# A change to a kernel

A Trainium2 kernel in raw Bass. Each change is traced through the code before it is run; then its result is given, and at the end why.

## The inputs

From the reference program:

~~~python
kernel_name = 'mk_gnn_ffn_d2_gnn_r8_2027c5'
~~~

The reference program's inputs, by name, type and shape:

~~~text
x: float32 [1250, 512]
src: int32 [41250]
dst: int32 [41250]
L0_gnn_wc: float32 [512, 512]
L0_gnn_wn: float32 [512, 512]
L0_gnn_bias: float32 [512]
L0_ffn_ln_g: float32 [512]
L0_ffn_ln_b: float32 [512]
L0_ffn_Wq: float32 [512, 512]
L0_ffn_Wk: float32 [512, 512]
L0_ffn_Wv: float32 [512, 512]
L0_ffn_Wo: float32 [512, 512]
L0_ffn_qn_g: float32 [64]
L0_ffn_kn_g: float32 [64]
L0_ffn_gate_W: float32 [512, 8]
L0_ffn_gate_b: float32 [8]
L0_ffn_W1: float32 [8, 512, 256]
L0_ffn_b1: float32 [8, 256]
L0_ffn_W2: float32 [8, 256, 512]
L0_ffn_b2: float32 [8, 512]
L1_gnn_W_self: float32 [512, 512]
L1_gnn_W_neigh: float32 [512, 512]
L1_gnn_bias: float32 [512]
L1_gnn_gamma: float32 [512]
L1_gnn_beta: float32 [512]
L1_ffn_pos_w: float32 [512, 1, 3]
L1_ffn_pos_b: float32 [512]
L1_ffn_qkv_w: float32 [1536, 512]
L1_ffn_qkv_b: float32 [1536]
L1_ffn_wo_w: float32 [512, 512]
L1_ffn_wo_b: float32 [512]
~~~

## The kernel

This version passes the check below. Parts that the changes do not touch are left out, as marked.

~~~python
from contextlib import ExitStack
import concourse.bass as bass
from concourse import mybir
F32 = mybir.dt.float32
F16 = mybir.dt.float16
I32 = mybir.dt.int32
ALU = mybir.AluOpType
ACT = mybir.ActivationFunctionType
AX_X = mybir.AxisListType.X
P = 128
N = 1250
NT = (N + P - 1) // P
NP = NT * P
TAIL = N - (NT - 1) * P
D = 512
KD = D // P
H = 8
DH = D // H
HP = H // 2
NE = 41250
# ... lines 21 to 30 left out
TAKEN = -3e38
CH = 320
NCH = NP // CH
BANK = 512
def pieces(n, most=BANK):
    return [(a, min(most, n - a)) for a in range(0, n, most)]
class Stage:
    def __init__(self, nc, m, ctx, name):
        m.stages += 1
        self.nc, self.ctx, self.name = nc, ctx, f"{name}{m.stages}"
    def signals(self, names):
        return [self.ctx.enter_context(self.nc.semaphore(f"{self.name}_{n}")) for n in names.split()]
    def sb(self, name, shape, dt=F32):
        return self.ctx.enter_context(self.nc.sbuf_tensor(f"{self.name}_{name}", shape, dt))
    def psum(self, name, shape):
        return self.ctx.enter_context(self.nc.psum_tensor(f"{self.name}_{name}", shape, F32))
# ... lines 47 to 52 left out
        block = ctx.enter_context(nc.Block())
        @block.sync
        def _(sp):
            x = io["x"]
            sp.wait_ge(s_zeroed, 1)
            sp.dma_start(m.X[0:TAIL, NT - 1, :], x[(NT - 1) * P:N, :]).then_inc(s_nodes, 16)
            for a in (0, 3, 6):
                sp.dma_start(m.X[:, a:a + 3, :], x[a * P:(a + 3) * P, :].rearrange("(t p) d -> p t d", p=P)
                             ).then_inc(s_nodes, 16)
            sp.wait_ge(s_nodes, 64)
        @block.scalar
        def _(act):
            for vec, name in ((m.bias0, "L0_gnn_bias"), (m.bias1, "L1_gnn_bias"), (m.gamma1, "L1_gnn_gamma"),
                              (m.beta1, "L1_gnn_beta"), (m.wo_b, "L1_ffn_wo_b")):
                act.dma_start(vec[:, :], io[name].rearrange("(a d) -> a d", a=1).broadcast_to([P, D])
                              ).then_inc(s_small, 16)
            act.dma_start(m.v_b[:, :], io["L1_ffn_qkv_b"][2 * D:3 * D].rearrange("(a d) -> a d", a=1)
                          .broadcast_to([P, D])).then_inc(s_small, 16)
            act.wait_ge(s_small, 96)
# ... lines 72 to 92 left out
        def _(dve):
            dve.memset(m.X[:, NT - 1, :], 0.0).then_inc(s_zeroed, 1)
            dve.wait_ge(s_made, 12)
            dve.tensor_copy(m.ruler[:, :], ruler_i[:, :])
            dve.tensor_copy(m.ident16[:, :], m.identf[:, :])
            for t in range(NT):
                if t == 0:
                    dve.wait_ge(s_nodes, 64)
                dve.bn_stats(m.stats[:, t, :], m.X[:, t, :])
# ... lines 102 to 104 left out
        (s_step, s_root) = s.signals(
            "step root")
        tmp = s.sb("tmp", [P, 3, NT])
        block = ctx.enter_context(nc.Block())
        @block.scalar
        def _(act):
            act.wait_ge(s_step, NT)
            act.activation(tmp[:, 0, :], m.mv[:, :, 1], ACT.Sqrt, bias=m.eps[:, 0:1]).then_inc(s_root, 1)
            if twice:
                act.wait_ge(s_step, NT + 3)
                act.activation(tmp[:, 2, :], tmp[:, 1, :], ACT.Sqrt, bias=m.eps[:, 0:1]).then_inc(s_root, 1)
# ... lines 116 to 135 left out
def count_edges(nc, m, io):
    with ExitStack() as ctx:
# ... lines 138 to 159 left out
        block = ctx.enter_context(nc.Block())
        full = NE // P
        rest = NE - full * P
# ... lines 163 to 165 left out
        def _(sp):
            sp.wait_ge(s_blank, 1)
            for n, name in enumerate(("src", "dst")):
                e = io[name]
                for g in range(EG):
                    rows = min(P, full - g * P)
                    sp.dma_start(raw[0:rows, n, g, :], e[g * P * P:(g * P + rows) * P].rearrange(
                        "(t p) -> t p", p=P)).then_inc(s_edges, 16)
                sp.dma_start(raw[last_p:last_p + 1, n, last_g, 0:rest], e[full * P:NE].rearrange(
                    "(a p) -> a p", a=1)).then_inc(s_edges, 16)
        @block.gpsimd
        def _(pool):
            pool.iota(tile_i[:, :], [[P, EG]], base=0, channel_multiplier=1).then_inc(s_tiles, 1)
# ... lines 179 to 288 left out
        def _(act):
            for opened in (s_drained, s_kept):
                act.sem_inc(opened, 1)
            with act.Fori(0, NT) as j:
                act.wait_ge(s_closed, j + 1)
                act.activation(m.A[:, bass.ds(j, 1), :], ps_a[:, 0:NP], ACT.Copy,
                               accum_out=m.deg_d[:, bass.ds(j, 1)]).then_inc(s_drained, 1)
            with act.Fori(0, NT) as j:
                act.wait_ge(s_flipped, j + 1)
                act.activation(m.AT[:, bass.ds(j, 1), :], ps_a[:, 0:NP], ACT.Copy,
                               accum_out=m.deg_s[:, bass.ds(j, 1)]).then_inc(s_kept, 1)
# ... lines 300 to 304 left out
        block = ctx.enter_context(nc.Block())
        @block.scalar
        def _(act):
            for t in range(NT):
                act.activation(xn[:, t, :], m.X[:, t, :], ACT.Identity, bias=m.shift[:, t:t + 1],
                               scale=m.scale[:, t:t + 1]).then_inc(s_rows, 1)
        @block.vector
        def _(dve):
            for t in range(NT):
                dve.wait_ge(s_rows, t + 1)
                dve.tensor_copy(hi[:, t, :], xn[:, t, :]).then_inc(s_high, 1)
        @block.gpsimd
        def _(pool):
            for t in range(NT):
                pool.wait_ge(s_high, t + 1)
                pool.tensor_tensor(lo[:, t, :], xn[:, t, :], hi[:, t, :], ALU.subtract)
# ... lines 321 to 326 left out
        block = ctx.enter_context(nc.Block())
        @block.tensor
        def _(pe):
            with pe.Fori(0, NCH) as c:
                for f in range(KD):
                    pe.wait_ge(s_kept_a if f % 2 else s_kept_v, 2 * c + 1)
                    for t in range(NT):
                        for part in (hi, lo):
                            mm = pe.matmul(ps[:, f, 0:CH], part[:, t, f * P:(f + 1) * P],
                                           adj[:, t, bass.ts(c, CH)],
                                           start=(t == 0 and part is hi), stop=(t == NT - 1 and part is lo))
                    mm.then_inc(s_summed, 1)
        @block.vector
        def _(dve):
            for opened in (s_kept_v,):
                dve.sem_inc(opened, 1)
            with dve.Fori(0, NCH) as c:
                for f in (0, 2):
                    dve.wait_ge(s_summed, KD * c + f + 1)
                    dve.tensor_copy(agg[:, f, bass.ts(c, CH)], ps[:, f, 0:CH]).then_inc(s_kept_v, 1)
        @block.scalar
        def _(act):
            for opened in (s_kept_a,):
                act.sem_inc(opened, 1)
            with act.Fori(0, NCH) as c:
                for f in (1, 3):
                    act.wait_ge(s_summed, KD * c + f + 1)
                    act.copy(agg[:, f, bass.ts(c, CH)], ps[:, f, 0:CH]).then_inc(s_kept_a, 1)
def graph_rows(nc, m, xn, agg, w_own, w_near, deg, bias, affine=None):
    with ExitStack() as ctx:
# ... lines 357 to 366 left out
        sc = s.sb("sc", [P, 2, 3])
        inv = s.sb("inv", [P, NT])
        ps_t = s.psum("ps_t", [P, 2, KD, P])
        ps_n = s.psum("ps_n", [P, 2, BANK])
        ps_o = s.psum("ps_o", [P, 2, BANK])
        block = ctx.enter_context(nc.Block())
        @block.gpsimd
        def _(pool):
            with pool.Fori(0, NT // 2) as i:
                for u in range(2):
                    pool.wait_ge(s_free_t, 2 * i + 1)
                    pool.tensor_copy(xs[:, u, :], xn[:, bass.ds(2 * i + u, 1), :]).then_inc(s_rows_in, 1)
        @block.scalar
        def _(act):
            with act.Fori(0, NT // 2) as i:
                for u in range(2):
                    t = 2 * i + u
                    act.wait_ge(s_near_done, 2 * i + 1)
                    act.copy(near[:, u, :, :], agg[:, :, bass.ts(t, P)]).then_inc(s_near_in, 1)
                    if affine:
                        act.wait_ge(s_step, 9 * t + 4)
                        act.activation(sc[:, u, 0:1], mv[:, u, 1:2], ACT.Sqrt, bias=m.eps[:, 0:1]
                                       ).then_inc(s_root, 1)
# ... lines 390 to 413 left out
        def _(dve):
# ... lines 415 to 426 left out
            with dve.Fori(0, NT // 2) as i:
                for u in range(2):
# ... lines 429 to 440 left out
                    if affine:
# ... lines 442 to 448 left out
                        dve.tensor_scalar(hs, hs, mv[:, u, 0:1], sc[:, u, 1:2],
                                          ALU.subtract, ALU.mult).then_inc(s_step, 1)
                        dve.wait_ge(s_step, c * t + 6)
                        dve.tensor_tensor(hs, hs, affine[0][:, :], ALU.mult).then_inc(s_step, 1)
                        dve.wait_ge(s_step, c * t + 7)
                        dve.tensor_tensor(hs, hs, affine[1][:, :], ALU.add).then_inc(s_step, 1)
                        dve.wait_ge(s_step, c * t + 8)
                    dve.tensor_tensor(x_t, x_t, hsum[:, u:u + 1, :], ALU.add).then_inc(s_step, 1)
                    dve.wait_ge(s_step, c * t + c)
                    dve.bn_stats(m.stats[:, bass.ds(t, 1), :], x_t).then_inc(s_free_ps, 1)
def turn_weights(nc, m, raws, outs):
    with ExitStack() as ctx:
        s = Stage(nc, m, ctx, "tw")
        (s_turned, s_kept) = s.signals(
            "turned kept")
        ps = s.psum("ps", [P, 2, KD, P])
        block = ctx.enter_context(nc.Block())
        work = [(raw, out, b) for raw, out in zip(raws, outs) for b in range(raw.shape[1])]
        @block.tensor
        def _(pe):
            for n, (raw, out, b) in enumerate(work):
                if n >= 2:
                    pe.wait_ge(s_kept, n - 1)
                for k in range(KD):
                    mm = pe.transpose(ps[:, n % 2, k, :], raw[:, b, k * P:(k + 1) * P], m.identf[:, :])
                mm.then_inc(s_turned, 1)
        @block.vector
        def _(dve):
            for n, (raw, out, b) in enumerate(work):
                dve.wait_ge(s_turned, n + 1)
                dve.tensor_copy(out[:, :, b * P:(b + 1) * P], ps[:, n % 2, :, :]).then_inc(s_kept, 1)
def causal_qkv(nc, m, io, QO, KT, V):
    with ExitStack() as ctx:
# ... lines 482 to 495 left out
        ps_t = s.psum("ps_t", [P, 2, KD, P])
        ps_q = s.psum("ps_q", [P, 2, BANK])
        ps_v = s.psum("ps_v", [P, BANK])
        ps_r = s.psum("ps_r", [P, 2, KD, P])
        block = ctx.enter_context(nc.Block())
# ... lines 501 to 512 left out
        def _(act):
            for opened in (s_v_kept, s_q_kept, s_k_kept, s_root):
                act.sem_inc(opened, 1)
            act.wait_ge(s_wts, 16 * 9)
            act.wait_ge(s_gained, 1)
            with act.Fori(0, NT // 2) as i:
                for u in range(2):
                    t = 2 * i + u
                    act.wait_ge(s_turned, 2 * i + 1)
                    act.activation(hn[:, u, :], m.X[:, bass.ds(t, 1), :], ACT.Identity,
                                   bias=m.shift[:, bass.ds(t, 1)], scale=m.scale[:, bass.ds(t, 1)]
                                   ).then_inc(s_rows, 1)
                    for n, done in enumerate((s_q_ps, s_k_ps)):
                        act.wait_ge(done, t + 1)
# ... lines 527 to 533 stand in the diff
                    act.activation(QO[:, :, bass.ts(t, P)], ps_r[:, 0, :, :], ACT.Copy,
                                   scale=gains[:, 2 * KD:2 * KD + 1]).then_inc(s_q_kept, 1)
                    act.wait_ge(s_qk_turned, 2 * t + 3)
                    act.activation(KT[:, :, bass.ts(t, P)], ps_r[:, 1, :, :], ACT.Copy,
                                   scale=gains[:, 2 * KD + 1:2 * KD + 2]).then_inc(s_k_kept, 1)
        @block.vector
        def _(dve):
            for opened in (s_summed, s_cols, s_step):
                dve.sem_inc(opened, 1)
            dve.wait_ge(s_wts, 16 * 9)
            dve.tensor_scalar(gains[:, 2 * KD + 1:2 * KD + 2], gains[:, 2 * KD + 1:2 * KD + 2], float(DH) ** 0.5,
                              None, ALU.mult).then_inc(s_gained, 1)
            with dve.Fori(0, NT // 2) as i:
                for u in range(2):
                    t = 2 * i + u
                    dve.wait_ge(s_turned, t + 2)
# ... lines 550 to 554 left out
                    for n in range(2):
# ... lines 556 to 558 left out
                        dve.tensor_reduce(ss[:, 0, n, :], sq[:, n, :].rearrange("p (h d) -> p h d", h=H),
                                          AX_X, ALU.add).then_inc(s_summed, 1)
                    dve.wait_ge(s_root, t + 2)
                    dve.reciprocal(ss[:, 2, :, :], ss[:, 1, :, :]).then_inc(s_step, 1)
                    dve.wait_ge(s_step, 3 * t + 2)
                    for n in range(2):
                        dve.wait_ge(s_qk_turned, 2 * t + n + 1)
                        dve.tensor_tensor(qn[:, n, :].rearrange("p (h d) -> p h d", h=H),
# ... lines 567 to 572 stand in the diff
                pe.sem_inc(opened, 1)
            pe.wait_ge(s_wts, 16 * 9)
            with pe.Fori(0, NT // 2) as i:
                for u in range(2):
                    t = 2 * i + u
                    pe.wait_ge(s_rows, t + 1)
                    pe.wait_ge(s_cols, 2 * i + 1)
                    for k in range(KD):
                        mm = pe.transpose(ps_t[:, u, k, :], hn[:, u, k * P:(k + 1) * P], m.identf[:, :])
                    mm.then_inc(s_turned, 1)
                    pe.wait_ge(s_cols, t + 2)
                    pe.wait_ge(s_step, 3 * t + 1)
                    for w, ps, done in ((wq, ps_q[:, 0, :], s_q_ps), (wk, ps_q[:, 1, :], s_k_ps),
                                        (wv, ps_v[:, :], s_v_ps)):
                        if w is wv:
                            pe.wait_ge(s_v_kept, t + 1)
                        for k in range(KD):
                            mm = pe.matmul(ps, ht[:, u, k, :], w[:, k, :], start=(k == 0), stop=(k == KD - 1))
                        mm.then_inc(done, 1)
                    for n, kept in enumerate((s_q_kept, s_k_kept)):
                        pe.wait_ge(s_step, 3 * t + 2 + n + 1)
                        pe.wait_ge(kept, t + 1)
# ... lines 595 to 773 stand in the diff
        (s_small, s_w2, s_rows, s_turned, s_cols, s_y_ps, s_y_kept, s_logits, s_expd, s_step, s_gate,
         s_gate_t, s_gate_row, s_spread, s_hid, s_gelu, s_mixed, s_out, s_added) = s.signals(
            "small w2 rows turned cols y_ps y_kept logits expd step gate gate_t gate_row "
            "spread hid gelu mixed out added")
        wo = s.sb("wo", [P, KD, D])
# ... lines 779 to 781 left out
        b2 = s.sb("b2", [EX, D])
# ... lines 783 to 788 left out
        ps_t = s.psum("ps_t", [P, KD, P])
# ... lines 790 to 794 left out
        block = ctx.enter_context(nc.Block())
        QB = FB // 4
        @block.sync
        def _(sp):
            sp.dma_start(wo[:, :, :], io["L0_ffn_Wo"].rearrange("(k p) n -> p k n", p=P)).then_inc(s_small, 16)
            sp.dma_start(gw[:, :, :], io["L0_ffn_gate_W"].rearrange("(k p) e -> p k e", p=P)).then_inc(s_small, 16)
            sp.dma_start(gb[:, :], io["L0_ffn_gate_b"].rearrange("(a e) -> a e", a=1)).then_inc(s_small, 16)
            sp.dma_start(b1[:, :], io["L0_ffn_b1"].rearrange("e (b p) -> p (e b)", p=P)).then_inc(s_small, 16)
            sp.dma_start(b2[:, :], io["L0_ffn_b2"]).then_inc(s_small, 16)
            weights2(sp, s_w2)
            sp.wait_ge(s_small, 80)
        @block.gpsimd
        def _(pool):
            with pool.Fori(0, NT // 2) as i:
                for u in range(2):
                    t = 2 * i + u
                    pool.wait_ge(s_turned, 2 * i + 1)
                    pool.tensor_copy(os_[:, u, :, :], QO[:, :, bass.ts(t, P)]).then_inc(s_rows, 1)
        @block.tensor
        def _(pe):
            for opened in (s_turned, s_out, s_y_ps, s_gate_t):
                pe.sem_inc(opened, 1)
# ... lines 817 to 819 left out
            with pe.Fori(0, NT // 2) as i:
                for u in range(2):
# ... lines 822 to 826 left out
                    mm.then_inc(s_turned, 1)
# ... lines 828 to 848 left out
                    pe.transpose(ps_g[0:EX, P:2 * P], g[:, 3, :], m.identf[:, :]).then_inc(s_gate_t, 1)
# ... lines 850 to 862 left out
        def _(act):
# ... lines 864 to 866 left out
            with act.Fori(0, NT // 2) as i:
                for u in range(2):
# ... lines 869 to 872 left out
                    act.activation(g[:, 0, :], ps_g[:, 0:EX], ACT.Exp, bias=g[:, 1, 0:1],
                                   accum_out=g[:, 1, 1:2]).then_inc(s_expd, 1)
                    act.wait_ge(s_out, t + 1)
                    for q in range(QB):
                        act.wait_ge(s_hid, QB * t + q + 1)
                        for b in range(4):
                            f = 4 * q + b
                            act.activation(hid[:, f, :], ps_h[:, q % 2, b, :], ACT.Gelu_apprx_tanh,
                                           bias=b1[:, f:f + 1]).then_inc(s_gelu, 1)
        @block.vector
        def _(dve):
            for opened in (s_cols, s_gate_row, s_added):
                dve.sem_inc(opened, 1)
            with dve.Fori(0, NT // 2) as i:
                for u in range(2):
# ... lines 888 to 911 left out
                    dve.tensor_tensor(x_t, x_t, ps_x[:, :].unsqueeze(1), ALU.add).then_inc(s_added, 1)
                    dve.wait_ge(s_added, t + 2)
                    dve.bn_stats(m.stats[:, bass.ds(t, 1), :], x_t).then_inc(s_step, 1)
def conv_cols(nc, m, io, ct):
    with ExitStack() as ctx:
        s = Stage(nc, m, ctx, "cv")
        (s_small, s_rows, s_turned, s_cols, s_edge, s_mid, s_step) = s.signals(
            "small rows turned cols edge mid step")
# ... lines 920 to 922 left out
        ps_t = s.psum("ps_t", [P, 2, KD, P])
        block = ctx.enter_context(nc.Block())
        @block.sync
        def _(sp):
            sp.dma_start(taps[:, :, 0:3], io["L1_ffn_pos_w"].rearrange("(k p) a c -> p k (a c)", p=P)
                         ).then_inc(s_small, 16)
            sp.dma_start(taps[:, :, 3:4], io["L1_ffn_pos_b"].rearrange("(k p a) -> p k a", p=P, a=1)
                         ).then_inc(s_small, 16)
            sp.wait_ge(s_small, 32)
        @block.tensor
        def _(pe):
            for opened in (s_turned,):
                pe.sem_inc(opened, 1)
            with pe.Fori(0, NT // 2) as i:
                for u in range(2):
# ... lines 938 to 941 left out
                    mm.then_inc(s_turned, 1)
        @block.scalar
        def _(act):
            with act.Fori(0, NT // 2) as i:
                for u in range(2):
                    t = 2 * i + u
                    act.wait_ge(s_turned, 2 * i + 1)
                    act.activation(zn[:, u, :], m.X[:, bass.ds(t, 1), :], ACT.Identity,
                                   bias=m.shift[:, bass.ds(t, 1)], scale=m.scale[:, bass.ds(t, 1)]
# ... lines 951 to 953 left out
            for k in range(KD):
                act.activation(ct[:, k, :], z[:, k, 1:NP + 1], ACT.Identity, scale=taps[:, k, 1:2],
                               bias=taps[:, k, 3:4]).then_inc(s_mid, 1)
        @block.vector
        def _(dve):
            for opened in (s_cols,):
                dve.sem_inc(opened, 1)
            with dve.Fori(0, NT // 2) as i:
                for u in range(2):
                    t = 2 * i + u
                    dve.wait_ge(s_turned, t + 2)
                    dve.tensor_copy(z[:, :, bass.ds(t * P + 1, P)], ps_t[:, u, :, :]).then_inc(s_cols, 1)
            dve.wait_ge(s_cols, NT + 1)
            dve.memset(z[:, :, 0:1], 0.0).then_inc(s_edge, 1)
            dve.memset(z[:, :, N + 1:NP + 2], 0.0).then_inc(s_edge, 1)
            dve.wait_ge(s_edge, 2)
            dve.wait_ge(s_small, 32)
            for k in range(KD):
                dve.wait_ge(s_mid, k + 1)
                for n, tap in enumerate((0, 2)):
                    dve.scalar_tensor_tensor(out=ct[:, k, :], in0=z[:, k, tap:tap + NP], scalar=taps[:, k, tap:tap + 1],
                                             in1=ct[:, k, :], op0=ALU.mult, op1=ALU.add).then_inc(s_step, 1)
                    dve.wait_ge(s_step, 3 * k + n + 1)
                dve.tensor_tensor(ct[:, k, :], ct[:, k, :], z[:, k, 1:NP + 1], ALU.add).then_inc(s_step, 1)
def top_qkv(nc, m, io, ct, wt, QO, KT, V):
    with ExitStack() as ctx:
        s = Stage(nc, m, ctx, "tq")
        (s_small, s_projected, s_kept, s_cut, s_v_ps, s_v_kept) = s.signals(
            "small projected kept cut v_ps v_kept")
        qb = s.sb("qb", [P, 2 * KD])
        cs = s.sb("cs", [P, 2, KD, P])
        ps = s.psum("ps", [P, 4, BANK])
        ps_v = s.psum("ps_v", [P, 2, BANK])
        block = ctx.enter_context(nc.Block())
        scale = float(D) ** -0.5
        @block.sync
# ... lines 990 to 995 stand in the diff
                pe.sem_inc(opened, 1)
            with pe.Fori(0, NCH) as c:
                for f in range(2 * KD):
                    pe.wait_ge(s_kept, 2 * KD * c + max(f - 3, 0) + 1)
                    for k in range(KD):
                        mm = pe.matmul(ps[:, f % 4, 0:CH], wt[:, k, f * P:(f + 1) * P], ct[:, k, bass.ts(c, CH)],
                                       start=(k == 0), stop=(k == KD - 1))
                    mm.then_inc(s_projected, 1)
            with pe.Fori(0, NT // 2) as i:
                for u in range(2):
                    t = 2 * i + u
                    pe.wait_ge(s_cut, t + 1)
                    pe.wait_ge(s_v_kept, 2 * i + 1)
# ... lines 1009 to 1013 left out
        def _(act):
            with act.Fori(0, NT // 2) as i:
                for u in range(2):
                    t = 2 * i + u
                    act.wait_ge(s_v_ps, 2 * i + 1)
                    act.copy(cs[:, u, :, :], ct[:, :, bass.ts(t, P)]).then_inc(s_cut, 1)
        @block.vector
        def _(dve):
            for opened in (s_kept, s_v_kept):
                dve.sem_inc(opened, 1)
            dve.wait_ge(s_small, 16)
            with dve.Fori(0, NCH) as c:
                for f in range(2 * KD):
                    dve.wait_ge(s_projected, 2 * KD * c + f + 1)
                    out = (QO if f < KD else KT)[:, f % KD, bass.ts(c, CH)]
                    dve.tensor_scalar(out, ps[:, f % 4, 0:CH], qb[:, f:f + 1], scale if f < KD else 1.0,
                                      ALU.add, ALU.mult).then_inc(s_kept, 1)
            with dve.Fori(0, NT // 2) as i:
# ... lines 1032 to 1038 stand in the diff
        s = Stage(nc, m, ctx, "po")
        (s_rows, s_turned, s_cols, s_ps, s_step, s_final, s_stored) = s.signals(
            "rows turned cols ps step final stored")
        os_ = s.sb("os_", [P, 2, KD, P])
        ot = s.sb("ot", [P, 2, KD, P])
        ps_t = s.psum("ps_t", [P, 2, KD, P])
        ps_x = s.psum("ps_x", [P, 2, BANK])
        block = ctx.enter_context(nc.Block())
        @block.gpsimd
        def _(pool):
            with pool.Fori(0, NT // 2) as i:
                for u in range(2):
                    pool.wait_ge(s_turned, 2 * i + 1)
                    pool.tensor_copy(os_[:, u, :, :], QO[:, :, bass.ts(2 * i + u, P)]).then_inc(s_rows, 1)
        @block.tensor
        def _(pe):
            for opened in (s_turned, s_ps):
                pe.sem_inc(opened, 1)
            with pe.Fori(0, NT // 2) as i:
                for u in range(2):
# ... lines 1059 to 1063 left out
                    mm.then_inc(s_turned, 1)
# ... lines 1065 to 1070 left out
        def _(dve):
            for opened in (s_cols, s_final):
                dve.sem_inc(opened, 1)
            with dve.Fori(0, NT // 2) as i:
                for u in range(2):
                    t = 2 * i + u
                    x_t = m.X[:, bass.ds(t, 1), :]
                    dve.wait_ge(s_turned, t + 2)
                    dve.wait_ge(s_ps, 2 * i + 1)
                    dve.tensor_copy(ot[:, u, :, :], ps_t[:, u, :, :]).then_inc(s_cols, 1)
                    dve.tensor_tensor(x_t, x_t, m.wo_b[:, :].unsqueeze(1), ALU.add).then_inc(s_step, 1)
                    dve.wait_ge(s_step, t + 1)
                    dve.wait_ge(s_ps, t + 2)
                    dve.tensor_tensor(x_t, x_t, ps_x[:, u:u + 1, :], ALU.add).then_inc(s_final, 1)
        @block.sync
        def _(sp):
            for t in range(NT):
                rows = P if t < NT - 1 else TAIL
                sp.wait_ge(s_final, t + 2)
                sp.dma_start(out[t * P:t * P + rows, :], m.X[0:rows, t, :]).then_inc(s_stored, 16)
            sp.wait_ge(s_stored, 16 * NT)
def load(nc, name, pairs):
    with ExitStack() as ctx:
        done = ctx.enter_context(nc.semaphore(f"{name}_loaded"))
        block = ctx.enter_context(nc.Block())
        @block.sync
        def _(sp):
            for dst, src in pairs:
                sp.dma_start(dst, src).then_inc(done, 16)
            sp.wait_ge(done, 16 * len(pairs))
def rows_of(w):
    return w.rearrange("(k p) n -> p k n", p=P)
class Memory:
    def __init__(self, nc, ctx):
        def sb(name, shape, dt=F32):
            return ctx.enter_context(nc.sbuf_tensor(name, shape, dt))
# ... lines 1107 to 1109 left out
        self.identf = sb("identf", [P, P])
        self.ident16 = sb("ident16", [P, P], F16)
        self.ruler = sb("ruler", [P, NP], F16)
        self.causal = sb("causal", [P, P])
# ... lines 1114 to 1123 left out
        self.bias0, self.bias1, self.gamma1, self.beta1, self.wo_b, self.v_b = (
            sb(name, [P, D]) for name in ("bias0", "bias1", "gamma1", "beta1", "wo_b", "v_b"))
def build(nc, io, out):
    with ExitStack() as whole, nc.allow_non_contiguous_dma(reason="vectors of a few hundred elements"):
        m = Memory(nc, whole)
        load_consts(nc, m, io)
        with ExitStack() as ctx:
            m.A = ctx.enter_context(nc.sbuf_tensor("A", [P, NT, NP], F16))
            wc = ctx.enter_context(nc.sbuf_tensor("wc", [P, KD, D], F32))
            wn = ctx.enter_context(nc.sbuf_tensor("wn", [P, KD, D], F32))
            count_edges(nc, m, io)
            load(nc, "g0", [(wc[:, :, :], rows_of(io["L0_gnn_wc"])), (wn[:, :, :], rows_of(io["L0_gnn_wn"]))])
            graph_layer(nc, m, m.A, m.deg_s, wc, wn, m.bias0)
        with ExitStack() as ctx:
# ... lines 1138 to 1144 stand in the diff
            w1 = ctx.enter_context(nc.sbuf_tensor("w1", [P, KD, EX * FF], F32))
            w2 = ctx.enter_context(nc.sbuf_tensor("w2", [P, FB, D], F32))
            w1_in = ctx.enter_context(nc.semaphore("w1_in"))
            def load_experts(sp, sem):
                for e in range(EX):
                    sp.dma_start(w1[:, :, e * FF:(e + 1) * FF], rows_of(io["L0_ffn_W1"][e])).then_inc(w1_in, 16)
                w2_rows = io["L0_ffn_W2"].rearrange("e (b p) n -> p (e b) n", p=P)
                for half in range(2):
                    a = half * FB // 2
                    sp.dma_start(w2[:, a:a + FB // 2, :], w2_rows[:, a:a + FB // 2, :]).then_inc(sem, 16)
            experts(nc, m, io, QO, w1, w2, (w1_in, 16 * EX), load_experts)
        with ExitStack() as ctx:
            raw = ctx.enter_context(nc.sbuf_tensor("raw_g", [P, 2, KD, D], F32))
            ws = ctx.enter_context(nc.sbuf_tensor("ws", [P, KD, D], F32))
            wn = ctx.enter_context(nc.sbuf_tensor("wn1", [P, KD, D], F32))
            load(nc, "g1", [(raw[:, 0, :, :], rows_of(io["L1_gnn_W_self"])),
                            (raw[:, 1, :, :], rows_of(io["L1_gnn_W_neigh"]))])
            turn_weights(nc, m, [raw[:, 0, :, :], raw[:, 1, :, :]], [ws, wn])
            graph_layer(nc, m, m.AT, m.deg_d, ws, wn, m.bias1, affine=(m.gamma1, m.beta1))
# ... lines 1164 to 1170 stand in the diff
                wt = pre.enter_context(nc.sbuf_tensor("wt", [P, KD, 3 * D], F32))
                with ExitStack() as r:
                    raw = r.enter_context(nc.sbuf_tensor("raw_q", [P, 4 * KD, D], F32))
                    load(nc, "f1", [(raw[:, 0:3 * KD, :], rows_of(io["L1_ffn_qkv_w"])),
                                    (raw[:, 3 * KD:4 * KD, :], rows_of(io["L1_ffn_wo_w"]))])
                    turn_weights(nc, m, [raw[:, 0:3 * KD, :], raw[:, 3 * KD:4 * KD, :]], [wt, wo])
                ct = pre.enter_context(nc.sbuf_tensor("ct", [P, KD, NP], F32))
                conv_cols(nc, m, io, ct)
                top_qkv(nc, m, io, ct, wt, QO, KT, V)
            attention(nc, m, QO, KT, V, top=True)
            project_out(nc, m, QO, wo, out)
def graph_layer(nc, m, adj, deg, w_own, w_near, bias, affine=None):
# ... lines 1183 to 1213 left out
~~~

## The check

Each version is built for the chip and then run in the instruction-level simulator with its race detector on. The run must end, and the outputs must be finite and agree with the reference within bounds. A version can fail by a data race, a semaphore race, a deadlock, NaN or inf, wrong values, a read of memory that it has not written, or a refusal by the build. The simulator fills memory that was never written with NaN and refuses most reads of bytes that still belong to an earlier tile.

## Change 1, to the kernel above

~~~diff
--- before.py
+++ after.py
@@ -527,7 +527,8 @@
                         act.wait_ge(s_summed, 2 * t + 1)
                         act.activation(sq[:, n, :], ps_q[:, n, :], ACT.Square).then_inc(s_sq, 1)
                     act.wait_ge(s_v_ps, t + 2)
-                    act.copy(V[:, bass.ds(t, 1), :], ps_v[:, :]).then_inc(s_v_kept, 1)
+                    act.copy(V[:, bass.ds(t, 1), :].rearrange("p t (h c) -> p (t h) c", h=H)[:, :, 0:DH],
+                             ps_v[:, :].rearrange("p (h c) -> p h c", h=H)).then_inc(s_v_kept, 1)
                     act.wait_ge(s_summed, 2 * t + 3)
                     act.activation(ss[:, 1, :, :], ss[:, 0, :, :], ACT.Sqrt, bias=m.eps[:, 1:2]).then_inc(s_root, 1)
                     act.wait_ge(s_qk_turned, 2 * t + 2)
@@ -567,6 +568,9 @@
                                           ps_q[:, n, :].rearrange("p (h d) -> p h d", h=H),
                                           ss[:, 2, n, :].unsqueeze(2).broadcast_to([P, H, DH]), ALU.mult
                                           ).then_inc(s_step, 1)
+        @block.gpsimd
+        def _(pool):
+            pool.memset(V[:, :, :].rearrange("p t (h c) -> p (t h) c", h=H)[:, :, DH:DH + 1], 1.0)
         @block.tensor
         def _(pe):
             for opened in (s_turned, s_qk_turned, s_v_ps):
@@ -595,179 +599,214 @@
                         for k in range(KD):
                             mm = pe.transpose(ps_r[:, n, k, :], qn[:, n, k * P:(k + 1) * P], m.identf[:, :])
                         mm.then_inc(s_qk_turned, 1)
-def attention(nc, m, QO, KT, V, top, prefetch=None):
-    steps = [(half, t) for half in range(2) for t in range(NT)]
-    SN = len(steps)
-    width = [NP if top else (t + 1) * P for _, t in steps]
-    groups = [pieces(w) for w in width]
-    before = [sum(len(g) for g in groups[:n]) for n in range(SN + 1)]
+def attention(nc, m, QO, KT, V, top):
+    SN = 2 * NT
+    def place(n):
+        n = n % SN
+        width = NP if top else (n % NT + 1) * P
+        return n // NT, n % NT, width, pieces(width)
+    before = [0]
+    for n in range(2 * SN):
+        before.append(before[-1] + len(place(n)[3]))
     GN = before[SN]
-    s_bufs, t_bufs = (1, 4) if top else (2, 1)
     with ExitStack() as ctx:
         s = Stage(nc, m, ctx, "at")
-        (s_clear, s_staged, s_scored, s_s_free, s_masked, s_maxed, s_topped, s_expd, s_probs,
-         s_turned, s_pt_kept, s_o_done, s_o_kept, s_step, s_passed) = s.signals(
-            "clear staged scored s_free masked maxed topped expd probs turned pt_kept "
-            "o_done o_kept step passed")
+        (s_clear, s_staged, s_scored, s_exp, s_masked, s_maxed, s_read, s_topped, s_rest, s_probs, s_turned,
+         s_kept, s_o_done, s_o_kept, s_step, s_passed) = s.signals(
+            "clear staged scored exp masked maxed read topped rest probs turned "
+            "kept o_done o_kept step passed")
         qs = s.sb("qs", [P, NP])
         ks = s.sb("ks", [P, NP])
-        vs = s.sb("vs", [P, NT, P])
-        pr = s.sb("pr", [P, 2, NP])
+        ex = s.sb("ex", [P, 2, NP])
         pt = s.sb("pt", [P, 2, NP])
         negm = s.sb("negm", [P, 2])
-        ssum = s.sb("ssum", [P, 2])
         rsum = s.sb("rsum", [P, 2])
         if top:
-            sc = s.sb("sc", [P, 2, N])
-            work = s.sb("work", [P, N])
+            left = s.sb("left", [P, 2, N])
+            pr = s.sb("pr", [P, 2, NP])
             m8 = s.sb("m8", [P, 2, 8])
-        ps_s = [s.psum(f"ps_s{b}", [P, 3 * BANK]) for b in range(s_bufs)]
-        ps_t = s.psum("ps_t", [P, t_bufs, BANK])
+        else:
+            pr = ex
+        ps_s = [s.psum(f"ps_s{b}", [P, 3 * BANK]) for b in range(2)]
+        ps_t = s.psum("ps_t", [P, BANK])
         ps_o = s.psum("ps_o", [P, BANK])
         block = ctx.enter_context(nc.Block())
-        if prefetch:
-            @block.sync
-            def _(sp):
-                prefetch(sp)
+        def each_pair(eng, program):
+            with eng.Fori(0, HP - 1) as i:
+                program(i, False)
+            program(HP - 1, True)
         @block.gpsimd
         def _(pool):
-            with pool.Fori(0, HP) as i:
-                pool.wait_ge(s_o_done, SN * i + 1)
-                pool.tensor_copy(qs[:, :], QO[:, bass.ds(i, 1), :]).then_inc(s_staged, 1)
+            def stage(i, half, scored):
+                r = slice(half * DH, (half + 1) * DH)
+                pool.wait_ge(s_scored, scored)
+                for w, (staged, rows) in enumerate(((qs, QO), (ks, KT))):
+                    pool.tensor_copy(staged[r, :], rows[r, bass.ds(i, 1), :]).then_inc(s_staged, 1)
+                    pool.wait_ge(s_staged, 4 * i + 2 * half + w + 1)
+            def subtract(i, n):
+                pool.wait_ge(s_rest, SN * i + n + 2)
+                pool.wait_ge(s_turned, GN * i + before[max(n - 1, 0)] + 1)
+                pool.tensor_tensor(pr[:, n % 2, 0:N], ex[:, n % 2, 0:N], left[:, n % 2, :], ALU.subtract
+                                   ).then_inc(s_probs, 1)
+                pool.wait_ge(s_probs, SN * i + n + 2)
+            def pair(i, last):
+                for n in range(SN):
+                    if top:
+                        subtract(i, n)
+                    if not last and n == NT:
+                        stage(i + 1, 0, SN * i + NT + 1)
+                    if not last and n == SN - 2:
+                        stage(i + 1, 1, SN * i + SN + 1)
+            if top:
+                pool.sem_inc(s_probs, 1)
+                pool.memset(pr[:, :, N:NP], 0.0).then_inc(s_clear, 1)
+                pool.wait_ge(s_clear, 1)
+            stage(0, 0, 1)
+            stage(0, 1, 1)
+            each_pair(pool, pair)
         @block.tensor
         def _(pe):
-            for opened in (s_o_done, s_turned):
+            for opened in (s_scored, s_o_done, s_turned):
                 pe.sem_inc(opened, 1)
-            with pe.Fori(0, HP) as i:
-                pe.wait_ge(s_staged, 3 * i + 3)
-                def scores(n):
-                    half, t = steps[n]
-                    r = slice(half * DH, (half + 1) * DH)
-                    pe.wait_ge(s_s_free, SN * i + max(n + 1 - s_bufs, 0) + 1)
-                    for a, w in pieces(width[n]):
-                        mm = pe.matmul(ps_s[n % s_bufs][:, a:a + w], qs[r, t * P:(t + 1) * P], ks[r, a:a + w],
-                                       start=True, stop=True)
-                    mm.then_inc(s_scored, 1)
-                def turn(n, g):
-                    c = before[n] + g
-                    if g == 0:
-                        pe.wait_ge(s_probs if top else s_s_free, SN * i + n + 2)
-                    pe.wait_ge(s_pt_kept, GN * i + max(c + 1 - t_bufs, 0) + 1)
-                    a, w = groups[n][g]
-                    for b in range(w // P):
-                        mm = pe.transpose(ps_t[:, c % t_bufs, b * P:(b + 1) * P],
-                                          pr[:, n % 2, a + b * P:a + (b + 1) * P], m.identf[:, :])
-                    mm.then_inc(s_turned, 1)
-                def weigh(n, g):
-                    half, t = steps[n]
-                    pe.wait_ge(s_pt_kept, GN * i + before[n] + g + 2)
-                    if g == 0:
-                        pe.wait_ge(s_o_kept, SN * i + n + 1)
-                    a, w = groups[n][g]
-                    for k in range(a // P, (a + w) // P):
-                        mm = pe.matmul(ps_o[:, 0:DH], pt[:, n % 2, k * P:(k + 1) * P],
-                                       vs[:, k, half * DH:(half + 1) * DH],
-                                       start=(k == 0), stop=(k == width[n] // P - 1))
-                    if g == len(groups[n]) - 1:
-                        mm.then_inc(s_o_done, 1)
-                scores(0)
+            def scores(i, n):
+                half, t, width, parts = place(n)
+                r = slice(half * DH, (half + 1) * DH)
+                pe.wait_ge(s_staged, 4 * i + 4 * (n // SN) + 2 * half + 2)
+                pe.wait_ge(s_exp, SN * i + max(n - 1, 0) + 1)
+                if top:
+                    pe.wait_ge(s_read, SN * i + max(n - 1, 0) + 1)
+                for a, w in parts:
+                    mm = pe.matmul(ps_s[n % 2][:, a:a + w], qs[r, t * P:(t + 1) * P],
+                                   ks[r, a:a + w], start=True, stop=True)
+                mm.then_inc(s_scored, 1)
+            def turn(i, n, g):
+                c = before[n] + g
+                if g == 0:
+                    pe.wait_ge(s_probs if top else s_exp, SN * i + n + 2)
+                pe.wait_ge(s_kept, GN * i + c + 1)
+                a, w = place(n)[3][g]
+                for b in range(w // P):
+                    mm = pe.transpose(ps_t[:, b * P:(b + 1) * P], pr[:, n % 2, a + b * P:a + (b + 1) * P],
+                                      m.identf[:, :])
+                mm.then_inc(s_turned, 1)
+            def weigh(i, n, g):
+                half, t, width, parts = place(n)
+                pe.wait_ge(s_kept, GN * i + before[n] + g + 2)
+                if g == 0:
+                    pe.wait_ge(s_o_kept, SN * i + n + 1)
+                a, w = parts[g]
+                for k in range(a // P, (a + w) // P):
+                    mm = pe.matmul(ps_o[:, 0:DH + 1], pt[:, n % 2, k * P:(k + 1) * P],
+                                   V[:, k, bass.ds((2 * i + half) * (DH + 1), DH + 1)],
+                                   start=(k == 0), stop=(k == width // P - 1))
+                if g == len(parts) - 1:
+                    mm.then_inc(s_o_done, 1)
+            def pair(i, last):
                 for n in range(SN):
-                    if top and n + 1 < SN:
-                        scores(n + 1)
-                    turn(n, 0)
-                    if not top and n + 1 < SN:
-                        scores(n + 1)
-                    for g in range(1, len(groups[n])):
-                        turn(n, g)
-                        weigh(n, g - 1)
-                    weigh(n, len(groups[n]) - 1)
+                    parts = place(n)[3]
+                    turn(i, n, 0)
+                    if not last or n + 2 < SN:
+                        scores(i, n + 2)
+                    for g in range(1, len(parts)):
+                        turn(i, n, g)
+                        weigh(i, n, g - 1)
+                    weigh(i, n, len(parts) - 1)
+            if top:
+                pe.wait_ge(s_clear, 1)
+            scores(0, 0)
+            scores(0, 1)
+            each_pair(pe, pair)
         @block.scalar
         def _(act):
-            for opened in (s_s_free, s_pt_kept):
+            for opened in (s_exp, s_kept, s_rest):
                 act.sem_inc(opened, 1)
-            with act.Fori(0, HP) as i:
-                act.wait_ge(s_o_done, SN * i + 1)
-                act.copy(vs[:, :, :], V[:, :, bass.ts(i, P)]).then_inc(s_staged, 1)
-                def keep(n):
-                    for g, (a, w) in enumerate(groups[n]):
-                        c = before[n] + g
-                        act.wait_ge(s_turned, GN * i + c + 2)
-                        if g == 0:
-                            act.wait_ge(s_o_done, SN * i + max(n - 1, 0) + 1)
-                        act.copy(pt[:, n % 2, a:a + w], ps_t[:, c % t_bufs, 0:w]).then_inc(s_pt_kept, 1)
-                for n in range(SN + 1):
-                    if n < SN and top:
-                        act.wait_ge(s_scored, SN * i + n + 1)
-                        act.wait_ge(s_topped, SN * i + max(n - 1, 0) + 1)
-                        act.copy(sc[:, n % 2, :], ps_s[0][:, 0:N]).then_inc(s_s_free, 1)
-                    if n < SN:
-                        act.wait_ge(s_maxed, SN * i + n + 1)
-                        act.wait_ge(s_turned, GN * i + before[max(n - 1, 0)] + 1)
+            def exponentials(i, n):
+                width = place(n)[2] if not top else N
+                act.wait_ge(s_maxed, SN * i + n + 1)
+                if top:
+                    act.wait_ge(s_probs, SN * i + max(n - 1, 0) + 1)
+                else:
+                    act.wait_ge(s_turned, GN * i + before[max(n - 1, 0)] + 1)
+                act.activation(ex[:, n % 2, 0:width], ps_s[n % 2][:, 0:width], ACT.Exp,
+                               bias=negm[:, n % 2:n % 2 + 1]).then_inc(s_exp, 1)
+            def rest(i, n):
+                if top:
+                    act.wait_ge(s_topped, SN * i + n + 2)
+                    act.activation(left[:, n % 2, :], left[:, n % 2, :], ACT.Exp, bias=negm[:, n % 2:n % 2 + 1]
+                                   ).then_inc(s_rest, 1)
+            def keep(i, n):
+                for g, (a, w) in enumerate(place(n)[3]):
+                    act.wait_ge(s_turned, GN * i + before[n] + g + 2)
+                    if g == 0:
+                        act.wait_ge(s_o_done, SN * i + max(n - 1, 0) + 1)
+                    act.copy(pt[:, n % 2, a:a + w], ps_t[:, 0:w]).then_inc(s_kept, 1)
+            def pair(i, last):
+                for n in range(SN):
+                    if not last or n + 1 < SN:
                         if top:
-                            act.activation(pr[:, n % 2, 0:N], sc[:, n % 2, :], ACT.Exp, bias=negm[:, n % 2:n % 2 + 1]
-                                           ).then_inc(s_expd, 1)
+                            rest(i, n + 1)
                         else:
-                            act.wait_ge(s_o_kept, SN * i + max(n - 1, 0) + 1)
-                            act.activation(pr[:, n % 2, 0:width[n]], ps_s[n % 2][:, 0:width[n]], ACT.Exp,
-                                           bias=negm[:, n % 2:n % 2 + 1],
-                                           accum_out=ssum[:, n % 2:n % 2 + 1]).then_inc(s_s_free, 1)
-                    if top and n >= 1:
-                        keep(n - 1)
-                    if not top and n < SN:
-                        keep(n)
+                            exponentials(i, n + 1)
+                    keep(i, n)
+                    if top and (not last or n + 2 < SN):
+                        exponentials(i, n + 2)
+            exponentials(0, 0)
+            if top:
+                rest(0, 0)
+                exponentials(0, 1)
+            each_pair(act, pair)
         @block.vector
         def _(dve):
-            for opened in (s_o_kept, s_topped, s_probs):
+            for opened in (s_o_kept, s_topped, s_read):
                 dve.sem_inc(opened, 1)
-            if top:
-                dve.memset(pr[:, :, N:NP], 0.0).then_inc(s_clear, 1)
-                dve.wait_ge(s_clear, 1)
-            with dve.Fori(0, HP) as i:
-                dve.wait_ge(s_o_done, SN * i + 1)
-                dve.tensor_copy(ks[:, :], KT[:, bass.ds(i, 1), 0:NP]).then_inc(s_staged, 1)
-                def divide(n):
-                    half, t = steps[n]
-                    dve.wait_ge(s_o_done, SN * i + n + 2)
-                    dve.reciprocal(rsum[:, n % 2:n % 2 + 1], ssum[:, n % 2:n % 2 + 1]).then_inc(s_step, 1)
-                    dve.wait_ge(s_step, SN * i + n + 1)
-                    dve.tensor_scalar(QO[:, bass.ds(i, 1), t * P + half * DH:t * P + (half + 1) * DH],
-                                      ps_o[:, 0:DH], rsum[:, n % 2:n % 2 + 1], None, ALU.mult).then_inc(s_o_kept, 1)
+            def largest(i, n):
+                half, t, width, parts = place(n)
+                nm = negm[:, n % 2:n % 2 + 1]
+                count = SN * i + n
+                logits = ps_s[n % 2]
+                dve.wait_ge(s_scored, count + 2)
+                if not top:
+                    own = logits[:, t * P:(t + 1) * P]
+                    dve.tensor_tensor(own, own, m.causal[:, :], ALU.add).then_inc(s_masked, 1)
+                    dve.wait_ge(s_masked, count + 1)
+                    dve.wait_ge(s_exp, SN * i + max(n - 1, 0) + 1)
+                    dve.tensor_reduce(nm, logits[:, 0:width], AX_X, ALU.max, negate=True).then_inc(s_maxed, 1)
+                    return
+                dve.sem_inc(s_passed, 1)
+                dve.max(m8[:, 0, :], logits[:, 0:N]).then_inc(s_masked, 1)
+                dve.wait_ge(s_masked, 2 * count + 1)
+                dve.wait_ge(s_rest, SN * i + max(n - 1, 0) + 1)
+                dve.tensor_scalar(nm, m8[:, 0, 0:1], -1.0, None, ALU.mult).then_inc(s_maxed, 1)
+                dve.wait_ge(s_probs, SN * i + max(n - 1, 0) + 1)
+                dve.sem_inc(s_passed, 1)
+                dve.match_replace(left[:, n % 2, :], m8[:, 0, :], logits[:, 0:N], TAKEN).then_inc(s_read, 1)
+                dve.wait_ge(s_read, count + 2)
+                dve.wait_ge(s_topped, count + 1)
+                dve.wait_ge(s_maxed, count + 1)
+                dve.sem_inc(s_passed, 1)
+                dve.max(m8[:, 1, :], left[:, n % 2, :]).then_inc(s_masked, 1)
+                dve.wait_ge(s_masked, 2 * count + 2)
+                dve.sem_inc(s_passed, 1)
+                dve.match_replace(left[:, n % 2, :], m8[:, 1, :], left[:, n % 2, :], TAKEN).then_inc(s_topped, 1)
+            def divide(i, n):
+                half, t = place(n)[0:2]
+                dve.wait_ge(s_o_done, SN * i + n + 2)
+                if n == 0:
+                    dve.wait_ge(s_staged, 4 * i + 4)
+                dve.wait_ge(s_o_kept, SN * i + max(n - 1, 0) + 1)
+                dve.reciprocal(rsum[:, n % 2:n % 2 + 1], ps_o[:, DH:DH + 1]).then_inc(s_step, 1)
+                dve.wait_ge(s_step, SN * i + n + 1)
+                dve.tensor_scalar(QO[:, bass.ds(i, 1), t * P + half * DH:t * P + (half + 1) * DH],
+                                  ps_o[:, 0:DH], rsum[:, n % 2:n % 2 + 1], None, ALU.mult).then_inc(s_o_kept, 1)
+            ahead = 2
+            def pair(i, last):
                 for n in range(SN):
-                    half, t = steps[n]
-                    g = SN * i + n
-                    nm = negm[:, n % 2:n % 2 + 1]
-                    if not top:
-                        dve.wait_ge(s_scored, g + 1)
-                        own = ps_s[n % 2][:, t * P:(t + 1) * P]
-                        dve.tensor_tensor(own, own, m.causal[:, :], ALU.add).then_inc(s_masked, 1)
-                        dve.wait_ge(s_masked, g + 1)
-                        dve.wait_ge(s_s_free, SN * i + max(n - 1, 0) + 1)
-                        dve.tensor_reduce(nm, ps_s[n % 2][:, 0:width[n]], AX_X, ALU.max, negate=True
-                                          ).then_inc(s_maxed, 1)
-                    else:
-                        dve.wait_ge(s_s_free, g + 2)
-                        dve.sem_inc(s_passed, 1)
-                        dve.max(m8[:, 0, :], sc[:, n % 2, :]).then_inc(s_masked, 1)
-                        dve.wait_ge(s_masked, 3 * g + 1)
-                        dve.tensor_scalar(nm, m8[:, 0, 0:1], -1.0, None, ALU.mult).then_inc(s_maxed, 1)
-                        dve.wait_ge(s_probs, g + 1)
-                        dve.sem_inc(s_passed, 1)
-                        dve.match_replace(work[:, :], m8[:, 0, :], sc[:, n % 2, :], TAKEN).then_inc(s_masked, 1)
-                        dve.wait_ge(s_masked, 3 * g + 2)
-                        dve.sem_inc(s_passed, 1)
-                        dve.max(m8[:, 1, :], work[:, :]).then_inc(s_masked, 1)
-                        dve.wait_ge(s_masked, 3 * g + 3)
-                        dve.sem_inc(s_passed, 1)
-                        dve.match_replace(work[:, :], m8[:, 1, :], work[:, :], TAKEN).then_inc(s_topped, 1)
-                        dve.wait_ge(s_topped, g + 2)
-                        dve.wait_ge(s_expd, g + 1)
-                        p = pr[:, n % 2, 0:N]
-                        dve.scalar_tensor_tensor(out=p, in0=work[:, :], scalar=TAKEN, in1=p, op0=ALU.is_equal,
-                                                 op1=ALU.mult, accum_out=ssum[:, n % 2:n % 2 + 1]
-                                                 ).then_inc(s_probs, 1)
-                    if n >= 1:
-                        divide(n - 1)
-                divide(SN - 1)
+                    if not last or n + ahead < SN:
+                        largest(i, n + ahead)
+                    divide(i, n)
+            for n in range(ahead):
+                largest(0, n)
+            each_pair(dve, pair)
 def experts(nc, m, io, QO, w1, w2, wts, weights2):
     with ExitStack() as ctx:
         s = Stage(nc, m, ctx, "ex")
@@ -990,6 +1029,9 @@
         def _(sp):
             sp.dma_start(qb[:, :], io["L1_ffn_qkv_b"][0:2 * D].rearrange("(k p) -> p k", p=P)).then_inc(s_small, 16)
             sp.wait_ge(s_small, 16)
+        @block.gpsimd
+        def _(pool):
+            pool.memset(V[:, :, :].rearrange("p t (h c) -> p (t h) c", h=H)[:, :, DH:DH + 1], 1.0)
         @block.tensor
         def _(pe):
             for opened in (s_v_ps,):
@@ -1032,7 +1074,9 @@
                 for u in range(2):
                     t = 2 * i + u
                     dve.wait_ge(s_v_ps, t + 2)
-                    dve.tensor_tensor(V[:, bass.ds(t, 1), :], ps_v[:, u:u + 1, :], m.v_b[:, :].unsqueeze(1), ALU.add
+                    dve.tensor_tensor(V[:, bass.ds(t, 1), :].rearrange("p t (h c) -> p (t h) c", h=H)[:, :, 0:DH],
+                                      ps_v[:, u, :].rearrange("p (h c) -> p h c", h=H),
+                                      m.v_b[:, :].rearrange("p (h c) -> p h c", h=H), ALU.add
                                       ).then_inc(s_v_kept, 1)
 def project_out(nc, m, QO, wo, out):
     with ExitStack() as ctx:
@@ -1138,7 +1182,7 @@
             QO = ctx.enter_context(nc.sbuf_tensor("QO", [P, KD, NP], F32))
             with ExitStack() as att:
                 KT = att.enter_context(nc.sbuf_tensor("KT", [P, KD, NP], F32))
-                V = att.enter_context(nc.sbuf_tensor("V", [P, NT, D], F32))
+                V = att.enter_context(nc.sbuf_tensor("V", [P, NT, H * (DH + 1)], F32))
                 norm_scales(nc, m, twice=True)
                 causal_qkv(nc, m, io, QO, KT, V)
                 attention(nc, m, QO, KT, V, top=False)
@@ -1164,7 +1208,7 @@
         with ExitStack() as ctx:
             QO = ctx.enter_context(nc.sbuf_tensor("QO1", [P, KD, NP], F32))
             KT = ctx.enter_context(nc.sbuf_tensor("KT1", [P, KD, NP], F32))
-            V = ctx.enter_context(nc.sbuf_tensor("V1", [P, NT, D], F32))
+            V = ctx.enter_context(nc.sbuf_tensor("V1", [P, NT, H * (DH + 1)], F32))
             wo = ctx.enter_context(nc.sbuf_tensor("wo1", [P, KD, D], F32))
             norm_scales(nc, m)
             with ExitStack() as pre:
~~~

### Trace

1. The diff, in order.
   - `causal_qkv`: the ACT copy into `V` becomes a copy into 8 heads of 64 columns inside a 65-column pitch. A Pool memset writes column 64 of each head to 1.0.
   - `attention`: `vs`, `ssum`, `sc`, `work` and `prefetch` go; `ex` and `left` come. `ps_s` is two tensors in both modes and `ps_t` is one bank. Pool now does staging and, in top mode, the subtraction. Pairs 0 to 2 run in a `Fori`, and pair 3 is peeled.
   - `top_qkv`: the same memset, and a 3-D `tensor_tensor` into `V`.
   - `build`: `V` and `V1` become `[P, NT, 520]`.

2. `V` layout. In `"p t (h c) -> p (t h) c"` with H=8, c is 65. The h step is 65 and the t step is 520 = 8*65, so t and h merge into 80 groups. ACT or DVE writes columns 0 to 63 and Pool writes 64; the bytes are disjoint. PE reads `V[:, k, bass.ds((2 * i + half) * (DH + 1), DH + 1)]`; for i=3, half=1 it starts at 455 and ends at 520, in range. The memset and the copies finish in an earlier Block. Lines 501 to 512 of `causal_qkv` are left out, so another Pool program there cannot be excluded.

3. Space. PSUM holds 2*3 + 1 + 1 = 8 banks, exactly full. In SBUF, top mode held 10240 (`qs`, `ks`) + 5120 + 10240 + 10240 + 10000 + 5000 = 50840 bytes. It now holds 10240 + 10240 (`ex`) + 10240 (`pt`) + 10000 (`left`) + 10240 (`pr`) = 50960. `V` adds 320. The growth is small, and causal mode shrinks. Some `Memory` fields are unseen.

4. Counts. Causal groups per half are 4*1 + 4*2 + 2*3 = 18, so GN=36; top has 20*3 = 60. `before` covers 2*SN steps, so n=20 and 21 resolve through `place`. SN is even, so n%2 keeps its slot across pairs.

5. Is `ps_s[n % 2]` free before PE rewrites it? `scores(i, n)` waits `s_exp >= SN*i + n`, opened at 1, so exponential n-2 is done. In trip i=0, `scores(0, 2)` needs 2, which is `exponentials(0,0)`. At i=1, `scores(1, 2)` needs 22: 21 exponentials, the last being global step 20. In top mode `s_read` adds the same for `match_replace`. The slot is free.

6. Staging. `stage(i + 1, 0, SN * i + NT + 1)` waits for 11 at i=0: ten scores done, so half 0 of `qs` and `ks` is unread from then on. Half 1 waits 21, all twenty. PE's `scores(0, 20)` waits `s_staged >= 4 + 0 + 2 = 6`, the first half of pair 1; `scores(1, 10)` waits 8. Does DVE overwrite `QO` chunk i before staging has read it? `divide(i, 0)` waits `s_staged >= 4*i + 4`, both halves. Later pairs are other chunks.

7. `ps_t`, `pt`, `ps_o`. `turn` waits `s_kept >= GN*i + c + 1`, so all c earlier copies out of the single bank are done. `weigh` waits one more, its own copy. `keep(i, n)` waits `s_o_done >= SN*i + n` for n above 0, which is weigh n-2; at n=0 it asks for all earlier ones, which PE issues before the next `turn`. `weigh` waits `s_o_kept >= SN*i + n + 1`, the previous divide. `divide` orders its reciprocal through `s_step`, and reuse of `rsum` through `s_o_kept`.

8. Causal `ex`, also `pr`: `exponentials` waits `s_turned >= GN*i + before[n-1] + 1`, every group of n-2. `negm` is rewritten after `s_exp` proves exponential n-2. Column 64 of `ps_o` is the row sum, because the moving operand's last column is ones. The diagonal keeps it at least near 1, so no division by zero.

9. Top values. `left` is the logits with 16 maxima set to -3e38, then exponentiated with the same bias; those become 0. `ex - left` is then the exponential at the sixteen and exactly 0 elsewhere, since both take the same fp32 value through the same function. `pr[:, :, N:NP]` is cleared before PE passes `s_clear`. The old mask gave the same set.

10. Top buffers. `match_replace` into `left[n%2]` waits `s_probs >= SN*i + n`, so subtract n-2 is done. `rest(n)` waits `s_topped >= n + 2`, step n. `subtract` waits `s_rest >= n + 2`; `exponentials(n)` stands before `rest(n)` on ACT, a strict FIFO, in the prologue (exp 0, rest 0, exp 1) and in the loop (exp n+2 at trip n, rest n+2 at trip n+1). `ex` reuse waits `s_probs >= n`. `m8[:, 0, :]` is reread only until `s_read` and `s_maxed`, both waited for before the next step. `m8[:, 1, :]` is covered by `s_topped >= count + 1`.

11. Can the top ring lock? At trip n, PE's `turn(n, 0)` needs subtract n, which needs rest n from ACT trip n-1, which needs DVE's step n from trip n-2. `scores(n+2)` needs exp n and read n, both earlier. `largest(n+2)` needs subtract n and rest n. `divide(n)` needs weigh n and hence keep n, behind rest n+1, whose input DVE issued in trip n-1. At the seam, `largest(i, 21)` needs subtract 19, which needs turn 17. Pool's half-1 stage after subtract 18 needs scores 19, from PE trip 17. It closes without a cycle. The last pair skips n+2 >= 20 on all engines alike.

12. Bank sharing in top mode. DVE's `match_replace(left..., logits[:, 0:N])` comes after `s_maxed` and waits `s_probs >= n`; ACT's `exponentials` waits the same two conditions. Nothing orders the two, and both read `ps_s[n % 2]`, three banks. The Trainium skill, on the PSUM page, says reads against reads by two engines in one bank and quadrant also collide on silicon. There is no overlap with a write, so no data value depends on the order. Whether the check's detector counts two reads as a conflict is not shown. This stays open and is the one real exposure.

13. Operand rules. Pool touches only SBUF in `stage`, `subtract` and the memsets. DVE's `max` and `match_replace` have one PSUM tensor input each, and the `V1` add has one PSUM and one SBUF input. `own` is fp32 PSUM. The PE output is 65 fp32 columns, inside one bank.

14. Weighing. Semaphore counts, slots, staging, shapes and values all close. Every write is ordered with its readers. The riskiest new access is the pair of unordered reads of `ps_s` by ACT and DVE; for rewriting, `pe.wait_ge(s_read, ...)` beside `pe.wait_ge(s_exp, ...)` closes it. If the detector flags simultaneous reads of a bank, the failure would be B. The forecast is a pass, with that doubt kept.

Verdict before the run: it passes the check (chance of passing: 64 in 100).

### Result

The version failed with a data race.

~~~text
PsumBankConflict: PSUM bank conflict (core 0): Activation READ(at24_ps_s0) and the earlier DVE READ(at24_ps_s0) both use PSUM bank 0, partitions 0-31, and nothing orders them: the earlier instruction is DVE instruction #1678 and engine Activation is only synchronized with DVE instructions through #1677.
Prior Instruction I-8346 : DVE MatchReplace out=[dt.float32@at24_left_set:[[2500, 128], [1, 1250]]] in=[dt.float32@at24_m8_set:[[16, 128], [1, 8]], dt.float32@at24_ps_s0_set:[[1536, 128], [1, 1250]]] imm_value=-3e+38  update:S[at24_read]++1
Current Instruction I-7680 : ACT Activation wait:S[at24_probs]>=1 out=[dt.float32@at24_ex_set:[[2560, 128], [1, 1250]]] in=[dt.float32@at24_ps_s0_set:[[1536, 128], [1, 1250]], dt.float32@at24_negm_set:[[2, 128], [1, 1]], 1, 0] func=ActivationFunctionType.Exp  update:S[at24_exp]++1
~~~

## Trying a fix

Step 12 already found this: Activation's `Exp` read of `at24_ps_s0` and DVE's `MatchReplace` #1678 are unordered in bank 0; Activation is synchronized only through #1677. `exponentials(i, n)` must wait for replacement n, `s_read >= SN * i + n + 2`; PE's existing waits cannot order the two readers.

~~~diff
--- before.py
+++ after.py
@@ -726,4 +726,5 @@
                 if top:
                     act.wait_ge(s_probs, SN * i + max(n - 1, 0) + 1)
+                    act.wait_ge(s_read, SN * i + n + 2)
                 else:
                     act.wait_ge(s_turned, GN * i + before[max(n - 1, 0)] + 1)
~~~

`s_read` opens at 1, so the new wait covers exactly the first replacement of step n. That replacement needs subtract n-2 and rest n-2, both before exponential n, so no cycle appears, including at steps 0, 20 and 21. PE already keeps the next scores behind `s_exp`. No storage changes. A fault in the later top-mode work that the stop hid remains possible, but the retraced waits show none. Chance of passing: 87 in 100.

The patched version passed the check.

The run confirms that ordering ACT's score read behind DVE's `match_replace` ends the bank conflict and that no second fault lay behind it; the patched version was not run on a chip. The patch cures the fault and gives up only the overlap of those two reads. By the printed counts, a wait of DVE's `match_replace` on this step's `s_exp` would order them the other way, but that was not run.

## Why change 1 failed

The PSUM page of the Trainium skill decides the case: two engines may not use one bank and quadrant at once, reads included. On a chip such reads raise `PSUM_COLLISION` and mostly return wrong data. Before the change only ACT read the scores in top mode, copying them into `sc`, and DVE's `max` and `match_replace` worked on `sc` and `work` in SBUF.

The trace in hindsight. Step 12 found the exact pair but left it open: "Whether the check's detector counts two reads as a conflict is not shown." The check's printed text lists a data race without naming bank conflicts, while the skill page that the step cites counts reads against reads. That rule, with an unordered pair already in hand, was reason to forecast a data race. The same step's "no data value depends on the order" is false, because that page reports wrong data from colliding reads.

Step 14 then kept a pass, at 64 in 100. The `pe.wait_ge(s_read, ...)` that it cites orders PE's rewrite of the banks, as it says, but does nothing between ACT and DVE. At n=0 both readers' `s_probs` thresholds were met by Pool's opening increment.

Step 8 gives the wrong reason for a nonzero row sum. The row's largest logit, whose exponential is 1 after `negm` is added, keeps the sum near 1 or above, and not the diagonal as such. The slot and ring counts in steps 5, 10 and 11 hold.

To carry over. When a change removes an SBUF copy of PSUM scores and lets two engines read the bank directly, list every access to that bank and require that semaphores order any two by different engines in the same 32-partition quadrant, directly or through other waits, reads against reads included.
